# A change to a kernel

A Trainium2 kernel in raw Bass. Each change is traced through the code before it is run; then its result is given, and at the end why.

## The inputs

From the reference program:

~~~python
kernel_name = 'mk_gnn_preln_d1_gnn_r8_2806d4'
_drawn_inputs = setup_inputs
def setup_inputs(seed: int=0):
    np.random.seed(seed)
    _w = jnp.asarray
    def _rec_inputs():
        import jax
        import jax.numpy as jnp
        _gk = jax.random.key(seed)
        x = -0.000202 + 1 * jax.random.normal(jax.random.fold_in(_gk, 1), (12500, 64), jnp.float32)
        src = jax.random.randint(jax.random.fold_in(_gk, 2), (400000,), 0, 12500, jnp.int32)
        dst = jax.random.randint(jax.random.fold_in(_gk, 3), (400000,), 0, 12500, jnp.int32)
        _o = jnp.argsort(dst, stable=True)
        src = src[_o]
        dst = dst[_o]
        return (x, src, dst)
    x, src, dst = _rec_inputs()
    def _L0_gnn_setup():
        import jax, jax.numpy as jnp
        import numpy as np
        N_NODES = 12500
        N_EDGES = 200000
        IN_CH = 64
        OUT_CH = 64
        key = jax.random.key(seed)
        k1, k2, k3, k4 = jax.random.split(key, 4)
        x = jax.random.normal(k1, (N_NODES, IN_CH), dtype=jnp.float32)
        edge_index = jax.random.randint(k2, (2, N_EDGES), 0, N_NODES, dtype=jnp.int64)
        W1 = jax.random.normal(k3, (2 * IN_CH, OUT_CH), dtype=jnp.float32) * (1.0 / np.sqrt(2 * IN_CH))
        b1 = jnp.zeros((OUT_CH,), dtype=jnp.float32)
        W2 = jax.random.normal(k4, (OUT_CH, OUT_CH), dtype=jnp.float32) * (1.0 / np.sqrt(OUT_CH))
        b2 = jnp.zeros((OUT_CH,), dtype=jnp.float32)
        return {'x': x, 'edge_index': edge_index, 'W1': W1, 'b1': b1, 'W2': W2, 'b2': b2}
    _L0_gnn_all = _L0_gnn_setup()
    _L0_gnn_in = {k: v for k, v in _L0_gnn_all.items() if k in ('W1', 'b1', 'W2', 'b2')}
    del _L0_gnn_all
    return {'x': x, 'src': src, 'dst': dst, 'L0_gnn_W1': _L0_gnn_in['W1'], 'L0_gnn_b1': _L0_gnn_in['b1'], 'L0_gnn_W2': _L0_gnn_in['W2'], 'L0_gnn_b2': _L0_gnn_in['b2']}
def setup_inputs(seed=0):
    import zlib
    import numpy as np
    out = dict(_drawn_inputs(seed))
    spreads = {'L0_gnn_b1': (0.0, 0.1), 'L0_gnn_b2': (0.0, 0.1)}
    factors = {}
    for name, (base, spread) in spreads.items():
        noise = np.random.default_rng([zlib.crc32(name.encode()), seed]).standard_normal(out[name].shape)
        drawn = base * np.exp(spread * noise) if base else spread * noise
        out[name] = jnp.asarray(drawn.astype(out[name].dtype))
    for name, factor in factors.items():
        out[name] = (out[name] * factor).astype(out[name].dtype)
    return out
~~~

## The kernel

This version passes the check below. Parts that the changes do not touch are left out, as marked.

~~~python
from contextlib import ExitStack
import concourse.bass as bass
from concourse import mybir
F32 = mybir.dt.float32
BF16 = mybir.dt.bfloat16
I32 = mybir.dt.int32
U32 = mybir.dt.uint32
ALU = mybir.AluOpType
ACT = mybir.ActivationFunctionType
AX_X = mybir.AxisListType.X
FLT_MAX = 3.4028234663852886e38
EPS = 1e-5
P = 128
FP16 = mybir.dt.float16
def edge_conv(nc, x, src, dst, W1, b1, W2, b2, out):
    N, C = x.shape
    E = src.shape[0]
    TILES = E // P
    CHUNK = 12
    RING = 26
    ITERS = TILES // (CHUNK * RING)
    CHUNKS = ITERS * RING
    TAIL = TILES - CHUNKS * CHUNK
    assert E == P * TILES and 0 < TAIL <= 8 and TAIL % 2 == 1
    W = CHUNK * C
    GROUP = 8
    GROUPS = (CHUNK + GROUP - 1) // GROUP
    NP = 125
    NJ = N // NP
    assert NP * NJ == N
    PIECES, PJ = 5, NJ // 5
    BLOCK = 400
    SAMPLES = E // BLOCK
    SCOLS = SAMPLES // NP
    assert SCOLS * NP == SAMPLES
    BLK_RING = 23
    BATCH = 10
    SEARCHES = NJ + 1
    AE_RING = 2
    KEEP = RING // 2
    SQUARES_AT, BLOCKS_AT = RING - 15, RING - 13
    assert RING % AE_RING == 0 and RING % 2 == 0 and BLK_RING * BLOCK <= 13 * W
    ZW, ZREP = 1250, 2
    ZEROS = TILES * C // (ZW * ZREP)
    OUT_OF_RANGE = float(1 << 22)
    OCTET = 8
    PAGES = -(-N // (OCTET * P))
    PARTS = 3
    QUARTER = 32
    assert N - (PAGES - 1) * OCTET * P <= OCTET * QUARTER and PARTS * QUARTER <= P
    SPARED = (9, 15, 20, 25)
    PICKED = [k for k in range(4, RING) if k not in SPARED]
    PICKS = len(PICKED)
    assert PICKS % 2 == 0
    def picks(k):
        return k in PICKED
    def pick_number(i, k):
        return i * PICKS + PICKED.index(k)
    def pick_half(k):
        return PICKED.index(k) % 2
    def gather_tiles(k, tiles=CHUNK):
        return tiles - 1 if picks(k) else tiles
    with ExitStack() as ctx:
        def sb(name, shape, dt=F32):
            return ctx.enter_context(nc.sbuf_tensor(name, shape, dt))
        def psum(name, shape, dt=F32):
            return ctx.enter_context(nc.psum_tensor(name, shape, dt))
        def sem(name):
            return ctx.enter_context(nc.semaphore(name))
        a_table = nc.dram_tensor("a_table", [N, C], F32).ap()
        b_table = nc.dram_tensor("b_table", [N, C], F32).ap()
        a_edges = nc.dram_tensor("a_edges", [E, C], F32).ap()
        states = nc.dram_tensor("states", [E, C], F32).ap()
        rows = sb("rows", [P, RING, W])
        a_fill = sb("a_fill", [P, AE_RING, W])
        state = sb("state", [P, 2, W])
        zt = sb("zt", [P, GROUPS, 512])
        src_idx = sb("src_idx", [P, RING, CHUNK], I32)
        same = sb("same", [P, TILES + CHUNK])
        keep = sb("keep", [P, KEEP, 2, CHUNK])
        dst_all = sb("dst_all", [P, TILES + 1], I32)
# ... lines 82 to 108 left out
        column = marks[:, 2, :, 0:SEARCHES]
# ... lines 110 to 131 left out
        ident_h = sb("ident_h", [P, P], FP16)
        ones_h = sb("ones_h", [P, P], FP16)
        page_keys = sb("page_keys", [P, PAGES], FP16)
        octets = sb("octets", [P, OCTET])
        key_bits = sb("key_bits", [P, 2, 2], I32)
        key_octet = sb("key_octet", [P, 2, 2])
# ... lines 138 to 140 left out
        key_diag = behind[:, 0:P].bitcast(FP16).rearrange("p (s e) -> p s e", s=2)
        key_row = behind[:, P:2 * P].bitcast(FP16).rearrange("p (s e) -> p s e", s=2)
        masked = behind[:, 2 * P:2 * P + OCTET * C].bitcast(F32).rearrange(
            "p (o c) -> p o c", c=C)
        octet_is = behind[:, 2 * P + OCTET * C:].bitcast(F32).rearrange(
            "p (k o) -> p k o", o=OCTET)
# ... lines 147 to 149 left out
        ps_g = psum("ps_g", [P, 2, 512])
        ps_k = ps_s[:, 0:P]
# ... lines 152 to 189 left out
        fill_init = sem("fill_init")
# ... lines 191 to 196 left out
        src_loaded = [sem(f"src_loaded{s}") for s in range(RING // 2)]
        gathered = [sem(f"gathered{s}") for s in range(RING)]
# ... lines 199 to 222 left out
        keys_spread = sem("keys_spread")
        keys_turned = sem("keys_turned")
        keys_ready = sem("keys_ready")
        keys_matched = sem("keys_matched")
        picked = sem("picked")
        chosen = sem("chosen")
        bits_split = sem("bits_split")
        bits_converted = sem("bits_converted")
        octet_masked = sem("octet_masked")
# ... lines 232 to 240 left out
        def at(index, column):
            return bass.IndirectOffsetOnAxis(ap=index[:, column:column + 1], axis=0)
        def pairs(tiles):
            return [(k, min(2, tiles - k)) for k in range(0, tiles, 2)]
        def groups(tiles):
            return [(g, min(GROUP, tiles - g * GROUP)) for g in range((tiles + GROUP - 1) // GROUP)]
        block = ctx.enter_context(nc.Block())
        @block.sync
        def _(sp):
# ... lines 250 to 259 left out
            sp.dma_start(src_idx[:, :, :].rearrange("p r k -> p (r k)"),
                         src_lanes[:, 0:RING * CHUNK]).then_inc(src_first, 16)
            sp.dma_start(dst_all[:, 1:], dst_lanes).then_inc(dst_loaded, 16)
            zero_row = state[:, :, :].rearrange("p s w -> p (s w)")[:, 0:ZW].rearrange(
                "p (r w) -> p r w", r=1).to_broadcast((P, ZREP, ZW))
            sp.wait_ge(zero_row_set, 1)
            store_b = {5 + 2 * q: q for q in range(PIECES)}
            store_a = {18 + q: q for q in range(PIECES)}
            def clear(z, half, turn):
                if turn is not None:
                    sp.wait_ge(zeros_stored[half], turn)
                sp.dma_start(a_lanes[:, bass.ds(z * ZW * ZREP, ZW * ZREP)].rearrange("p (r w) -> p r w", w=ZW),
                             zero_row).then_inc(zeros_stored[half], 16)
            def load_page(g):
                if g == 0:
# ... lines 275 to 288 left out
            BUSY = 50
# ... lines 290 to 304 left out
            with sp.Fori(BUSY // 2, ZEROS // 2) as i:
                for half in range(2):
                    clear(i * 2 + half, half, i * 16)
            for half in range(2):
                sp.wait_ge(zeros_stored[half], 16 * ZEROS // 2)
            sp.wait_ge(a_scattered, 16 * NJ)
            sp.wait_ge(page_part, PAGES * PARTS)
            def load_a(c, k, tiles=CHUNK):
                sp.wait_ge(a_free, c + 1)
                sp.dma_start(a_fill[:, k % AE_RING, 0:tiles * C],
                             a_lanes[:, bass.ds(c * W, tiles * C)]).then_inc(a_loaded[k % AE_RING], 16)
            for k in range(RING // 2):
                sp.sem_inc(src_loaded[k], 32)
            with sp.Fori(0, ITERS - 1) as i:
                for k in range(RING):
                    load_a(i * RING + k, k)
                    sp.wait_ge(gathered[k], (i + 1) * 16 * gather_tiles(k))
                    sp.dma_start(src_idx[:, k, :], src_lanes[:, bass.ds((i * RING + RING + k) * CHUNK, CHUNK)]
                                 ).then_inc(src_loaded[k // 2], 16)
            for k in range(RING):
                load_a((ITERS - 1) * RING + k, k)
                if k == 0:
                    sp.wait_ge(gathered[0], ITERS * 16 * CHUNK)
                    sp.dma_start(src_idx[:, 0, 0:TAIL], src_lanes[:, CHUNKS * CHUNK:TILES]
                                 ).then_inc(src_loaded[0], 16)
            load_a(CHUNKS, RING, TAIL)
            sp.wait_ge(picked, ITERS * PICKS + 2)
            sp.dma_start(xs[0:NP, :, :], x_nodes).then_inc(x_again, 16)
            for g in range(NJ // BATCH):
                sp.wait_ge(out_ready, g + 1)
# ... lines 335 to 338 left out
        def _(pool):
            nc.gpsimd.iota(rank_i[:, :], pattern=[[1, P + 1]], base=0, channel_multiplier=0).then_inc(pool_ranks, 1)
            nc.gpsimd.iota(page_i[:, :], pattern=[[P, PAGES]], base=0, channel_multiplier=1).then_inc(pool_ranks, 1)
            nc.gpsimd.iota(nid_i[0:NP, :], pattern=[[1, SEARCHES]], base=0, channel_multiplier=NJ).then_inc(pool_const, 1)
            nc.gpsimd.memset(ones[:, :], 1.0).then_inc(pool_step, 1)
            nc.gpsimd.memset(ident[:, :], 0.0).then_inc(pool_step, 1)
            nc.gpsimd.iota(lane_i[:, 0:1], pattern=[[0, 1]], base=-1, channel_multiplier=TILES).then_inc(pool_const, 1)
            pool.wait_ge(pool_step, 2)
            nc.gpsimd.affine_select(out=ident[:, :], in_=ident[:, :], compare_op=ALU.not_equal, fill=1.0, base=0,
                                    pattern=[[-1, P]], channel_multiplier=1).then_inc(pool_const, 1)
            def gather_chunk(slot, tiles=CHUNK):
                for t in range(gather_tiles(slot, tiles)):
                    nc.gpsimd.indirect_dma_start(
                        out=rows[:, slot, t * C:(t + 1) * C], out_offset=None,
                        in_=b_table, in_offset=at(src_idx[:, slot, :], t)).then_inc(gathered[slot], 16)
            def search(a, b):
                for j in range(a, min(b, SEARCHES)):
                    if j >= BLK_RING:
                        pool.wait_ge(blk_used, j - BLK_RING + 1)
                    nc.gpsimd.indirect_dma_start(
                        out=blocks[0:NP, j % BLK_RING, :], out_offset=None,
                        in_=dst_blocks, in_offset=at(blk_idx[0:NP, :], j)).then_inc(blk_loaded[j % BLK_RING], 16)
            pool.wait_ge(blk_ready, 1)
            search(0, SEARCHES)
            pool.wait_ge(src_first, 16)
            pool.wait_ge(b_stored, 16 * PIECES)
            for c in range(RING):
                if c == BLOCKS_AT:
                    pool.wait_ge(blk_used, SEARCHES)
                gather_chunk(c)
            pool.wait_ge(lane_idx_ready, 1)
            pool.wait_ge(a_stored, 16 * PIECES)
            pool.wait_ge(scatter_ready, 1)
            for half in range(2):
                pool.wait_ge(zeros_stored[half], 16 * ZEROS // 2)
            nc.gpsimd.indirect_dma_start(
                out=a_fill[:, AE_RING - 1, W - C:W], out_offset=None,
                in_=a_table, in_offset=at(dst_all[:, :], 1)).then_inc(fill_init, 16)
            for j in range(NJ):
                nc.gpsimd.indirect_dma_start(
                    out=a_edges, out_offset=at(first_idx[0:NP, :], j), in_=a_rows[0:NP, j, :], in_offset=None,
                    bounds_check=E - 1, oob_is_err=False).then_inc(a_scattered, 16)
            with pool.Fori(1, ITERS) as i:
                for k in range(RING):
                    pool.wait_ge(z_turned, (i * RING + k - RING + 1) * GROUPS)
                    pool.wait_ge(src_loaded[k // 2], (i + 1) * 32)
                    pool.sem_inc(chunk_open, 1)
                    gather_chunk(k)
            pool.wait_ge(z_turned, (CHUNKS - RING + 1) * GROUPS)
            pool.wait_ge(src_loaded[0], ITERS * 32 + 16)
            gather_chunk(0, TAIL)
            pool.wait_ge(state_stored[0], 16 * (CHUNKS // 2 + 2))
            pool.wait_ge(state_stored[1], 16 * (CHUNKS // 2 + 1))
            nc.gpsimd.indirect_dma_start(
                out=head[:, :], out_offset=None, in_=states, in_offset=at(lane_i, 1)).then_inc(head_loaded, 16)
            pool.wait_ge(head_ready, 1)
            nc.gpsimd.indirect_dma_start(
                out=states, out_offset=at(lane_i, 1), in_=head_new[:, :], in_offset=None).then_inc(head_stored, 16)
            pool.wait_ge(head_stored, 16)
            pool.wait_ge(maxima_preset, 1)
            for j in range(NJ):
                nc.gpsimd.indirect_dma_start(
# ... lines 401 to 403 left out
        def _(act):
            act.dma_start(smp_i[0:NP, :], dst_blocks[:, 0:1].rearrange("(p m) o -> p (m o)", p=NP),
                          allow_slow_non_contiguous=True).then_inc(samples_loaded, 16)
            act.dma_start(dst_all[1:P, 0:1], dst_lanes[0:P - 1, TILES - 1:TILES],
                          allow_slow_non_contiguous=True).then_inc(dst_loaded, 16)
            for h in range(2):
                act.dma_start(w1_raw[h * C:(h + 1) * C, :, :],
                              W1.rearrange("(h c) n -> c h n", h=2)).then_inc(weights_loaded, 16)
            counted = [0]
            def count_blocks(until):
                for j in range(counted[0], until):
                    act.wait_ge(blk_loaded[j % BLK_RING], 16 * (j // BLK_RING + 1))
                    if j >= 2:
                        act.wait_ge(blk_used, j - 1)
                    nc.scalar.activation(junk_act[0:NP, j % 2 * BLOCK:(j % 2 + 1) * BLOCK], blocks[0:NP, j % BLK_RING, :],
                                         ACT.Sign, scale=-1.0, bias=nid_half[0:NP, j:j + 1],
                                         accum_out=below[0:NP, j:j + 1]).then_inc(blk_used, 1)
                counted[0] = until
            def square(q):
                act.wait_ge(centred, q + 1)
                if q >= 1:
                    act.wait_ge(var_ready, q)
                nc.scalar.activation(squares[0:NP, :], xs[0:NP, q * PJ:(q + 1) * PJ, :].rearrange("p j c -> p (j c)"),
                                     ACT.Square).then_inc(squared, 1)
            def deviation(q):
                act.wait_ge(var_ready, q + 1)
                nc.scalar.activation(stat[0:NP, q, 3, :], stat[0:NP, q, 2, :], ACT.Sqrt, scale=1.0 / C,
                                     bias=eps[0:NP, :]).then_inc(sd_ready, 1)
            def evacuate(g):
                if g < NJ // 4:
                    act.wait_ge(ht_ps, g + 1)
                    if g >= 2:
                        act.wait_ge(ab_ps, g - 1)
                    nc.scalar.activation(ht[:, g % 2, 0:2 * NP], ps_t[:, g % 2, 0:2 * NP], ACT.Relu).then_inc(ht_ready, 1)
                if g >= 1:
                    act.wait_ge(a_ready, g)
                    nc.scalar.activation(xs[0:NP, 4 * (g - 1):4 * g, :],
                                         ps_m[0:NP, (g - 1) % 2, :].rearrange("p (j w) -> p j w", j=4)[:, :, C:2 * C],
                                         ACT.Copy).then_inc(b_ready, 1)
            act.wait_ge(consts_set, 1)
            for q in range(PIECES):
# ... lines 445 to 455 left out
            nc.scalar.activation(junk_act[:, 0:TILES], dst_all[:, 1:], ACT.Sign, scale=-1.0, bias=lane[:, 0:1],
                                 accum_out=lane[:, 1:2]).then_inc(first_count, 1)
            def flags(c, k, tiles=CHUNK):
                now = same[:, bass.ds(c * CHUNK, CHUNK)]
                nc.scalar.activation(keep[:, k % KEEP, 0, :], now, ACT.Relu)
                nc.scalar.activation(keep[:, k % KEEP, 1, :], now, ACT.Copy, scale=FLT_MAX).then_inc(keep_ready, 1)
            def step(c, k, i, tiles=CHUNK):
                if tiles == CHUNK:
                    flags(c + 1, k + 1)
                for g, n in groups(tiles):
                    act.wait_ge(z_turned, c * GROUPS + g + 1)
                    full = n // 2 * P
                    last = nc.scalar.activation(zt[:, g, 0:full], ps_t[:, g, 0:full], ACT.Relu)
                    if n % 2:
                        last = nc.scalar.activation(zt[0:C, g, full:full + P], ps_t[0:C, g, full:full + P], ACT.Relu)
                    last.then_inc(relu_done, 1)
                if picks(k + 4) and tiles == CHUNK:
                    n = pick_number(i, k + 4)
                    act.wait_ge(keys_turned, n + 1 + 2)
                    act.wait_ge(keys_matched, n - 1 + 2)
                    nc.scalar.activation(key_row[:, pick_half(k + 4), :], ps_k, ACT.Copy).then_inc(keys_ready, 1)
                act.wait_ge(max_step, c * CHUNK + tiles + 1)
                act.dma_start(state_lanes[:, bass.ds(c * W, tiles * C)], state[:, k % 2, 0:tiles * C]
                              ).then_inc(state_stored[k % 2], 16)
            for g in range(PAGES):
# ... lines 481 to 486 left out
                for t in range(PARTS):
                    if t >= 1:
                        act.wait_ge(page_left, 1 + g * (PARTS - 1) + t)
                    nc.scalar.activation(table[:, g, t, :], page[:, g % 2, :], ACT.Copy).then_inc(page_part, 1)
            act.wait_ge(page_part, PAGES * PARTS)
            for t in range(1, PARTS):
                quarter = slice(t * QUARTER, (t + 1) * QUARTER)
                nc.scalar.activation(table[quarter, PAGES - 1, 0, :], table[quarter, PAGES - 1, t, :],
                                     ACT.Copy).then_inc(table_ready, 1)
            act.wait_ge(same_ready, 1)
            flags(0, 0)
            for half in range(2):
                act.sem_inc(state_stored[half], 16)
            act.sem_inc(keys_ready, 1)
            act.wait_ge(a_scattered, 16 * NJ)
            nc.scalar.activation(a_rows[0:NP, :, :], b2_rows[0:NP, :].rearrange("p (o c) -> p o c", o=1)
                                 .to_broadcast((NP, NJ, C)), ACT.Copy, scale=-1.0).then_inc(maxima_preset, 1)
            with act.Fori(0, ITERS) as i:
                for k in range(RING):
                    step(i * RING + k, k, i)
            step(CHUNKS, 0, ITERS, TAIL)
            act.wait_ge(state_stored[0], 16 * (CHUNKS // 2 + 2))
            act.wait_ge(state_stored[1], 16 * (CHUNKS // 2 + 1))
        @block.tensor
        def _(pe):
            pe.wait_ge(samples_marked, 1)
            for m in range(SCOLS):
                nc.tensor.matmul(ps_s[0:NP, 0:SEARCHES], above[0:NP, m, 0:NP], ones_b[0:NP, :], start=m == 0, stop=False)
                last = nc.tensor.matmul(ps_s[0:NP, 0:SEARCHES], inside[0:NP, m, 0:NP], column[0:NP, m, :],
                                        start=False, stop=m == SCOLS - 1)
            last.then_inc(samples_counted, 1)
            pe.wait_ge(pool_const, 3)
            def turn_h(g):
                if 4 * g % PJ == 0:
                    pe.wait_ge(h_ready, 4 * g // PJ + 1)
                if g >= 2:
                    pe.wait_ge(ht_ready, g - 1)
                for a in range(2):
                    last = nc.tensor.transpose(ps_t[:, g % 2, a * NP:(a + 1) * NP],
                                               xs[0:NP, 4 * g + 2 * a:4 * g + 2 * a + 2, :].rearrange("p j c -> p (j c)"),
                                               ident[0:NP, 0:NP])
                last.then_inc(ht_ps, 1)
            def products(g):
                pe.wait_ge(ht_ready, g + 1)
                if g >= 2:
                    pe.wait_ge(a_ready, g - 1)
                    pe.wait_ge(b_ready, g - 1)
                for a in range(2):
                    last = nc.tensor.matmul(ps_m[0:NP, g % 2, a * 2 * P:(a + 1) * 2 * P], ht[:, g % 2, a * NP:(a + 1) * NP],
                                            w1_diag[:, :, :, :].rearrange("p h w n -> p (h w n)"), start=True, stop=True)
                last.then_inc(ab_ps, 1)
            pe.wait_ge(w1_ready, 4)
            for g in range(NJ // 4 + 1):
                if g < NJ // 4:
                    turn_h(g)
                if g >= 1:
                    products(g - 1)
            pe.wait_ge(blk_ready, 1)
            pe.wait_ge(diag_ready, 1)
            for f in range(2):
                last = nc.tensor.matmul(ps_s[0:C, f * P:(f + 1) * P], ones[:, 0:C], diag[:, f, :], start=True, stop=True)
            last.then_inc(caps_ps, 1)
            pe.wait_ge(w2_loaded, 32)
            pe.wait_ge(a_ready, NJ // 4)
            pe.wait_ge(b_ready, NJ // 4)
            w2_pair = w2_diag[:, :, :].rearrange("p h n -> p (h n)")
            def pick(i, k, pages):
                n = pick_number(i, k)
                half = pick_half(k)
                if pages[0] == 0:
                    pe.wait_ge(keys_matched, n + 1 + 2)
                    pe.wait_ge(chosen, n - 1 + 2)
                for g in pages:
                    for t in range(PARTS if g < PAGES - 1 else 1):
                        last = nc.tensor.matmul(ps_g[:, half, :], key_is[:, half, g, :], table[:, g, t, :],
                                                start=(g, t) == (0, 0), stop=g == PAGES - 1)
                if pages[-1] == PAGES - 1:
                    last.then_inc(picked, 1)
            def step(c, k, i, tiles=CHUNK):
                whole = tiles == CHUNK
                for g, n in groups(tiles):
                    pe.wait_ge(z_ready, c * GROUPS + g + 1)
                    for a, m in pairs(n):
                        t = g * GROUP + a
                        last = nc.tensor.transpose(ps_t[0:m * C, g, a * C:a * C + P],
                                                   rows[:, k, t * C:(t + m) * C], ident[:, :])
                    last.then_inc(z_turned, 1)
                if whole and picks(k + 2):
                    pick(i, k + 2, range(0, 4))
                for g, n in groups(tiles):
                    pe.wait_ge(relu_done, c * GROUPS + g + 1)
                    for a, m in pairs(n):
                        last = nc.tensor.matmul(ps_m[:, g, a * C:(a + m) * C], zt[0:m * C, g, a * C:a * C + P],
                                                w2_pair[0:m * C, 0:m * C], start=True, stop=True)
                    last.then_inc(messages, 1)
                if whole and picks(k + 4):
                    n = pick_number(i, k + 4)
                    pe.wait_ge(keys_spread, n + 1)
                    pe.wait_ge(keys_ready, n + 1)
                    nc.tensor.matmul(ps_k, ones_h[:, :], key_diag[:, pick_half(k + 4), :], start=True, stop=True).then_inc(keys_turned, 1)
                if whole and picks(k + 2):
                    pick(i, k + 2, range(4, PAGES))
            pe.sem_inc(picked, 2)
            pe.sem_inc(keys_turned, 2)
            pe.wait_ge(table_ready, PARTS - 1)
            pe.wait_ge(caps_ready, 1)
            with pe.Fori(0, ITERS) as i:
                for k in range(RING):
                    step(i * RING + k, k, i)
            step(CHUNKS, 0, ITERS, TAIL)
            pe.wait_ge(max_step, CHUNKS * CHUNK + TAIL + 1)
            nc.tensor.transpose(ps_s[0:C, P:2 * P], state[:, 0, (TAIL - 1) * C:TAIL * C], ident[:, :]).then_inc(last_turned, 1)
            pe.wait_ge(carry_ready, 1)
            nc.tensor.transpose(ps_s[:, 2 * P:2 * P + C], carry_cap[:, :], ident[0:C, 0:C]).then_inc(carry_turned, 1)
        @block.vector
        def _(dve):
            steps = [0]
            def link(instruction):
                steps[0] += 1
                instruction.then_inc(dve_step, 1)
                dve.wait_ge(dve_step, steps[0])
# ... lines 608 to 633 left out
            dve.wait_ge(pool_const, 3)
            nc.vector.tensor_scalar(nid_half[0:NP, :], nid_i[0:NP, :], -0.5, None, ALU.add).then_inc(consts_set, 1)
            dve.wait_ge(samples_counted, 1)
            link(nc.vector.tensor_scalar(blk[0:NP, :], ps_s[0:NP, 0:SEARCHES], -1.0, 0.0, ALU.add, ALU.max))
# ... lines 638 to 644 left out
            def piece(q):
                return xs[0:NP, q * PJ:(q + 1) * PJ, :]
            def spread(values):
                return values.rearrange("p (j o) -> p j o", o=1).to_broadcast((NP, PJ, C))
            def centre(q):
                dve.wait_ge(x_loaded[q], 16)
                s = stat[0:NP, q, :, :]
                link(nc.vector.tensor_reduce(s[:, 0, :], piece(q), AX_X, ALU.add))
                link(nc.vector.tensor_scalar(s[:, 1, :], s[:, 0, :], 1.0 / C, None, ALU.mult))
                nc.vector.tensor_tensor(piece(q), piece(q), spread(s[:, 1, :]), ALU.subtract).then_inc(centred, 1)
            def scale(q):
                s = stat[0:NP, q, :, :]
                dve.wait_ge(squared, q + 1)
                nc.vector.tensor_reduce(s[:, 2, :], squares[0:NP, :].rearrange("p (j c) -> p j c", c=C),
                                        AX_X, ALU.add).then_inc(var_ready, 1)
                dve.wait_ge(sd_ready, q + 1)
                link(nc.vector.reciprocal(s[:, 4, :], s[:, 3, :]))
                nc.vector.tensor_tensor(piece(q), piece(q), spread(s[:, 4, :]), ALU.mult).then_inc(h_ready, 1)
# ... lines 663 to 704 left out
            for t in range(1, PARTS):
                quarter = page_keys[t * QUARTER:(t + 1) * QUARTER, PAGES - 1:PAGES]
                nc.vector.tensor_scalar(quarter, quarter, -float(t * QUARTER), None, ALU.add)
            nc.vector.tensor_copy(octets[:, :], rank[:, 0:OCTET]).then_inc(picks_set, 1)
            for g in range(PAGES):
                for t in range(PARTS - 1):
# ... lines 711 to 713 left out
            for half in range(2):
                dve.wait_ge(zeros_stored[half], 16 * ZEROS // 2)
            nc.vector.memset(state[:, 1, W - C:W], -FLT_MAX).then_inc(a_free, AE_RING - 1)
            dve.wait_ge(fill_init, 16)
            dve.wait_ge(a_free, AE_RING - 1)
            dve.wait_ge(picks_set, 1)
            dve.sem_inc(max_step, 1)
# ... lines 721 to 723 left out
            def fill_ready(c, k, i):
                slot = k % AE_RING
                dve.wait_ge(a_loaded[slot], (i * (RING // AE_RING) + k // AE_RING + 1) * 16)
                dve.wait_ge(keep_ready, c + 1)
            def fill(c, k, t):
                slot = k % AE_RING
                if t == 0:
                    before = a_fill[:, (slot - 1) % AE_RING, W - C:W]
                else:
                    before = a_fill[:, slot, (t - 1) * C:t * C]
                    dve.wait_ge(fill_step, c * CHUNK + t)
                if t == 1:
                    dve.sem_inc(a_free, 1)
                here = a_fill[:, slot, t * C:(t + 1) * C]
                nc.vector.scalar_tensor_tensor(here, before, keep[:, k % KEEP, 0, t:t + 1], here,
                                               ALU.mult, ALU.add).then_inc(fill_step, 1)
            def add(c, k, i, tiles=CHUNK):
                dve.wait_ge(fill_step, (c + 1) * CHUNK)
                dve.wait_ge(gathered[k], i * (16 * gather_tiles(k)) + 16 * gather_tiles(k, tiles))
                if picks(k):
                    dve.wait_ge(chosen, pick_number(i, k) + 1 + 2)
                for g, n in groups(tiles):
                    part = slice(g * GROUP * C, (g * GROUP + n) * C)
                    nc.vector.tensor_tensor(rows[:, k, part], rows[:, k, part], a_fill[:, k % AE_RING, part],
                                            ALU.add).then_inc(z_ready, 1)
# ... lines 749 to 758 left out
                nc.vector.scalar_tensor_tensor(state[:, half, t * C:(t + 1) * C], before,
                                               keep[:, k % KEEP, 1, t:t + 1], ps_m[:, g, r * C:(r + 1) * C],
                                               ALU.min, ALU.max).then_inc(max_step, 1)
            def split_src(k, i):
                column = src_idx[:, k, CHUNK - 1:CHUNK]
                dve.wait_ge(src_loaded[k // 2], (i + 1) * 32)
                nc.vector.tensor_scalar(key_bits[:, pick_half(k), 0:1], column, 3, None, ALU.logical_shift_right)
                nc.vector.tensor_scalar(key_bits[:, pick_half(k), 1:2], column, OCTET - 1, None,
                                        ALU.bitwise_and).then_inc(bits_split, 1)
            def convert_bits(k, i):
                dve.wait_ge(bits_split, pick_number(i, k) + 1)
                nc.vector.tensor_copy(key_octet[:, pick_half(k), :], key_bits[:, pick_half(k), :]).then_inc(bits_converted, 1)
            def spread_keys(k, i):
                n = pick_number(i, k)
                dve.wait_ge(bits_converted, n + 1)
                dve.wait_ge(keys_turned, n - 1 + 2)
                nc.vector.tensor_scalar(octet_is[:, k, :], octets[:, :], key_octet[:, pick_half(k), 1:2], None, ALU.is_equal)
                nc.vector.tensor_scalar(key_diag[:, pick_half(k), :], ident_h[:, :], key_octet[:, pick_half(k), 0:1], None,
                                        ALU.mult).then_inc(keys_spread, 1)
            def match_keys(k, i):
                n = pick_number(i, k)
                half = pick_half(k)
                dve.wait_ge(keys_ready, n + 1 + 1)
                dve.wait_ge(picked, n - 1 + 2)
                nc.vector.tensor_tensor(
                    key_is[:, half, :, :],
                    key_row[:, half, :].rearrange("p (o e) -> p o e", o=1).to_broadcast((P, PAGES, P)),
                    page_keys[:, :].rearrange("p (g o) -> p g o", o=1).to_broadcast((P, PAGES, P)),
                    ALU.is_equal).then_inc(keys_matched, 1)
            def mask(k, i):
                n = pick_number(i, k)
                dve.wait_ge(picked, n + 1 + 2)
                dve.wait_ge(keys_spread, n + 1)
                dve.wait_ge(chosen, n + 2)
                nc.vector.tensor_tensor(
                    masked[:, :, :], ps_g[:, pick_half(k), :].rearrange("p (o c) -> p o c", c=C),
                    octet_is[:, k, :].rearrange("p (o c) -> p o c", c=1).to_broadcast((P, OCTET, C)),
                    ALU.mult).then_inc(octet_masked, 1)
            def choose(k, i):
                dve.wait_ge(octet_masked, pick_number(i, k) + 1)
                nc.vector.tensor_reduce(rows[:, k, W - C:W], masked[:, :, :].rearrange("p o c -> p c o"),
                                        AX_X, ALU.add).then_inc(chosen, 1)
            LEAD = 4
            fill_ready(0, 0, 0)
            for t in range(CHUNK):
                fill(0, 0, t)
            with dve.Fori(0, ITERS) as i:
                for k in range(RING):
                    c = i * RING + k
                    add(c, k, i)
                    if picks(k + 4):
                        split_src(k + 4, i)
                    if picks(k + 1):
                        mask(k + 1, i)
                    if picks(k + 4):
                        convert_bits(k + 4, i)
                    if picks(k + 1):
                        choose(k + 1, i)
                    if picks(k + 4):
                        spread_keys(k + 4, i)
                    if picks(k + 3):
                        match_keys(k + 3, i)
                    fill_ready(c + 1, (k + 1) % RING, i + (k + 1) // RING)
                    dve.wait_ge(state_stored[k % 2], (i * (RING // 2) + k // 2 + 1) * 16)
                    for t in range(CHUNK + LEAD):
# ... lines 824 to 827 left out
            add(CHUNKS, 0, ITERS, TAIL)
            dve.wait_ge(state_stored[0], (ITERS * (RING // 2) + 1) * 16)
            for t in range(TAIL):
                maximum(CHUNKS, 0, t)
# ... lines 832 to 846 left out
_INS = ["x", "src", "dst", "L0_gnn_W1", "L0_gnn_b1", "L0_gnn_W2", "L0_gnn_b2"]
def kernel(**inputs):
# ... lines 849 to 854 left out
    for name in _INS:
        a = _np.ascontiguousarray(inputs[name])
        arrays[f"in_{name}_dram"] = a
        args.append(nc.dram_tensor(f"in_{name}_dram", a.shape, _mybir.dt.from_np(a.dtype), kind="ExternalInput").ap())
    shape = arrays["in_x_dram"].shape
    args.append(nc.dram_tensor("out_dram", shape, _mybir.dt.float32, kind="ExternalOutput").ap())
# ... lines 861 to 864 left out
~~~

## The check

Each version is built for the chip and then run in the instruction-level simulator with its race detector on. The run must end, and the outputs must be finite and agree with the reference within bounds. A version can fail by a data race, a semaphore race, a deadlock, NaN or inf, wrong values, a read of memory that it has not written, or a refusal by the build. The simulator fills memory that was never written with NaN and refuses most reads of bytes that still belong to an earlier tile.

## Change 1, to the kernel above

~~~diff
--- before.py
+++ after.py
@@ -48,18 +48,8 @@
     PARTS = 3
     QUARTER = 32
     assert N - (PAGES - 1) * OCTET * P <= OCTET * QUARTER and PARTS * QUARTER <= P
-    SPARED = (9, 15, 20, 25)
-    PICKED = [k for k in range(4, RING) if k not in SPARED]
-    PICKS = len(PICKED)
-    assert PICKS % 2 == 0
-    def picks(k):
-        return k in PICKED
-    def pick_number(i, k):
-        return i * PICKS + PICKED.index(k)
-    def pick_half(k):
-        return PICKED.index(k) % 2
-    def gather_tiles(k, tiles=CHUNK):
-        return tiles - 1 if picks(k) else tiles
+    KEYS_AHEAD, MATCH_AHEAD, PICK_AHEAD, CHOOSE_AHEAD = 4, 3, 2, 1
+    GATHERED = CHUNK - 1
     with ExitStack() as ctx:
         def sb(name, shape, dt=F32):
             return ctx.enter_context(nc.sbuf_tensor(name, shape, dt))
@@ -318,17 +308,19 @@
             with sp.Fori(0, ITERS - 1) as i:
                 for k in range(RING):
                     load_a(i * RING + k, k)
-                    sp.wait_ge(gathered[k], (i + 1) * 16 * gather_tiles(k))
+                    sp.wait_ge(gathered[k], (i + 1) * 16 * GATHERED)
                     sp.dma_start(src_idx[:, k, :], src_lanes[:, bass.ds((i * RING + RING + k) * CHUNK, CHUNK)]
                                  ).then_inc(src_loaded[k // 2], 16)
             for k in range(RING):
                 load_a((ITERS - 1) * RING + k, k)
                 if k == 0:
-                    sp.wait_ge(gathered[0], ITERS * 16 * CHUNK)
+                    sp.wait_ge(gathered[0], ITERS * 16 * GATHERED)
                     sp.dma_start(src_idx[:, 0, 0:TAIL], src_lanes[:, CHUNKS * CHUNK:TILES]
                                  ).then_inc(src_loaded[0], 16)
+                    sp.sem_inc(src_loaded[0], 16)
+                    sp.sem_inc(src_loaded[1], 32)
             load_a(CHUNKS, RING, TAIL)
-            sp.wait_ge(picked, ITERS * PICKS + 2)
+            sp.wait_ge(picked, CHUNKS + PICK_AHEAD + 2)
             sp.dma_start(xs[0:NP, :, :], x_nodes).then_inc(x_again, 16)
             for g in range(NJ // BATCH):
                 sp.wait_ge(out_ready, g + 1)
@@ -346,8 +338,8 @@
             pool.wait_ge(pool_step, 2)
             nc.gpsimd.affine_select(out=ident[:, :], in_=ident[:, :], compare_op=ALU.not_equal, fill=1.0, base=0,
                                     pattern=[[-1, P]], channel_multiplier=1).then_inc(pool_const, 1)
-            def gather_chunk(slot, tiles=CHUNK):
-                for t in range(gather_tiles(slot, tiles)):
+            def gather_chunk(slot, tiles=GATHERED):
+                for t in range(tiles):
                     nc.gpsimd.indirect_dma_start(
                         out=rows[:, slot, t * C:(t + 1) * C], out_offset=None,
                         in_=b_table, in_offset=at(src_idx[:, slot, :], t)).then_inc(gathered[slot], 16)
@@ -368,12 +360,12 @@
                 gather_chunk(c)
             pool.wait_ge(lane_idx_ready, 1)
             pool.wait_ge(a_stored, 16 * PIECES)
+            nc.gpsimd.indirect_dma_start(
+                out=a_fill[:, AE_RING - 1, W - C:W], out_offset=None,
+                in_=a_table, in_offset=at(dst_all[:, :], 1)).then_inc(fill_init, 16)
             pool.wait_ge(scatter_ready, 1)
             for half in range(2):
                 pool.wait_ge(zeros_stored[half], 16 * ZEROS // 2)
-            nc.gpsimd.indirect_dma_start(
-                out=a_fill[:, AE_RING - 1, W - C:W], out_offset=None,
-                in_=a_table, in_offset=at(dst_all[:, :], 1)).then_inc(fill_init, 16)
             for j in range(NJ):
                 nc.gpsimd.indirect_dma_start(
                     out=a_edges, out_offset=at(first_idx[0:NP, :], j), in_=a_rows[0:NP, j, :], in_offset=None,
@@ -385,7 +377,7 @@
                     pool.sem_inc(chunk_open, 1)
                     gather_chunk(k)
             pool.wait_ge(z_turned, (CHUNKS - RING + 1) * GROUPS)
-            pool.wait_ge(src_loaded[0], ITERS * 32 + 16)
+            pool.wait_ge(src_loaded[0], (ITERS + 1) * 32)
             gather_chunk(0, TAIL)
             pool.wait_ge(state_stored[0], 16 * (CHUNKS // 2 + 2))
             pool.wait_ge(state_stored[1], 16 * (CHUNKS // 2 + 1))
@@ -459,7 +451,11 @@
                 now = same[:, bass.ds(c * CHUNK, CHUNK)]
                 nc.scalar.activation(keep[:, k % KEEP, 0, :], now, ACT.Relu)
                 nc.scalar.activation(keep[:, k % KEEP, 1, :], now, ACT.Copy, scale=FLT_MAX).then_inc(keep_ready, 1)
-            def step(c, k, i, tiles=CHUNK):
+            def copy_keys(c, k):
+                act.wait_ge(keys_turned, c + 1 + 2)
+                act.wait_ge(keys_matched, c - 1 + 2)
+                nc.scalar.activation(key_row[:, k % 2, :], ps_k, ACT.Copy).then_inc(keys_ready, 1)
+            def step(c, k, tiles=CHUNK):
                 if tiles == CHUNK:
                     flags(c + 1, k + 1)
                 for g, n in groups(tiles):
@@ -469,11 +465,8 @@
                     if n % 2:
                         last = nc.scalar.activation(zt[0:C, g, full:full + P], ps_t[0:C, g, full:full + P], ACT.Relu)
                     last.then_inc(relu_done, 1)
-                if picks(k + 4) and tiles == CHUNK:
-                    n = pick_number(i, k + 4)
-                    act.wait_ge(keys_turned, n + 1 + 2)
-                    act.wait_ge(keys_matched, n - 1 + 2)
-                    nc.scalar.activation(key_row[:, pick_half(k + 4), :], ps_k, ACT.Copy).then_inc(keys_ready, 1)
+                if tiles == CHUNK:
+                    copy_keys(c + KEYS_AHEAD, k + KEYS_AHEAD)
                 act.wait_ge(max_step, c * CHUNK + tiles + 1)
                 act.dma_start(state_lanes[:, bass.ds(c * W, tiles * C)], state[:, k % 2, 0:tiles * C]
                               ).then_inc(state_stored[k % 2], 16)
@@ -498,13 +491,15 @@
             for half in range(2):
                 act.sem_inc(state_stored[half], 16)
             act.sem_inc(keys_ready, 1)
+            for c in range(KEYS_AHEAD):
+                copy_keys(c, c)
             act.wait_ge(a_scattered, 16 * NJ)
             nc.scalar.activation(a_rows[0:NP, :, :], b2_rows[0:NP, :].rearrange("p (o c) -> p o c", o=1)
                                  .to_broadcast((NP, NJ, C)), ACT.Copy, scale=-1.0).then_inc(maxima_preset, 1)
             with act.Fori(0, ITERS) as i:
                 for k in range(RING):
-                    step(i * RING + k, k, i)
-            step(CHUNKS, 0, ITERS, TAIL)
+                    step(i * RING + k, k)
+            step(CHUNKS, 0, TAIL)
             act.wait_ge(state_stored[0], 16 * (CHUNKS // 2 + 2))
             act.wait_ge(state_stored[1], 16 * (CHUNKS // 2 + 1))
         @block.tensor
@@ -550,19 +545,22 @@
             pe.wait_ge(a_ready, NJ // 4)
             pe.wait_ge(b_ready, NJ // 4)
             w2_pair = w2_diag[:, :, :].rearrange("p h n -> p (h n)")
-            def pick(i, k, pages):
-                n = pick_number(i, k)
-                half = pick_half(k)
+            def turn_keys(c, k):
+                pe.wait_ge(keys_spread, c + 1)
+                pe.wait_ge(keys_ready, c + 1)
+                nc.tensor.matmul(ps_k, ones_h[:, :], key_diag[:, k % 2, :], start=True, stop=True).then_inc(keys_turned, 1)
+            def pick(c, k, pages):
+                half = k % 2
                 if pages[0] == 0:
-                    pe.wait_ge(keys_matched, n + 1 + 2)
-                    pe.wait_ge(chosen, n - 1 + 2)
+                    pe.wait_ge(keys_matched, c + 1 + 2)
+                    pe.wait_ge(chosen, c - 1 + 2)
                 for g in pages:
                     for t in range(PARTS if g < PAGES - 1 else 1):
                         last = nc.tensor.matmul(ps_g[:, half, :], key_is[:, half, g, :], table[:, g, t, :],
                                                 start=(g, t) == (0, 0), stop=g == PAGES - 1)
                 if pages[-1] == PAGES - 1:
                     last.then_inc(picked, 1)
-            def step(c, k, i, tiles=CHUNK):
+            def step(c, k, tiles=CHUNK):
                 whole = tiles == CHUNK
                 for g, n in groups(tiles):
                     pe.wait_ge(z_ready, c * GROUPS + g + 1)
@@ -571,29 +569,29 @@
                         last = nc.tensor.transpose(ps_t[0:m * C, g, a * C:a * C + P],
                                                    rows[:, k, t * C:(t + m) * C], ident[:, :])
                     last.then_inc(z_turned, 1)
-                if whole and picks(k + 2):
-                    pick(i, k + 2, range(0, 4))
+                if whole:
+                    pick(c + PICK_AHEAD, k + PICK_AHEAD, range(0, 4))
                 for g, n in groups(tiles):
                     pe.wait_ge(relu_done, c * GROUPS + g + 1)
                     for a, m in pairs(n):
                         last = nc.tensor.matmul(ps_m[:, g, a * C:(a + m) * C], zt[0:m * C, g, a * C:a * C + P],
                                                 w2_pair[0:m * C, 0:m * C], start=True, stop=True)
                     last.then_inc(messages, 1)
-                if whole and picks(k + 4):
-                    n = pick_number(i, k + 4)
-                    pe.wait_ge(keys_spread, n + 1)
-                    pe.wait_ge(keys_ready, n + 1)
-                    nc.tensor.matmul(ps_k, ones_h[:, :], key_diag[:, pick_half(k + 4), :], start=True, stop=True).then_inc(keys_turned, 1)
-                if whole and picks(k + 2):
-                    pick(i, k + 2, range(4, PAGES))
+                if whole:
+                    turn_keys(c + KEYS_AHEAD, k + KEYS_AHEAD)
+                    pick(c + PICK_AHEAD, k + PICK_AHEAD, range(4, PAGES))
             pe.sem_inc(picked, 2)
             pe.sem_inc(keys_turned, 2)
             pe.wait_ge(table_ready, PARTS - 1)
             pe.wait_ge(caps_ready, 1)
+            for c in range(KEYS_AHEAD):
+                turn_keys(c, c)
+            for c in range(PICK_AHEAD):
+                pick(c, c, range(PAGES))
             with pe.Fori(0, ITERS) as i:
                 for k in range(RING):
-                    step(i * RING + k, k, i)
-            step(CHUNKS, 0, ITERS, TAIL)
+                    step(i * RING + k, k)
+            step(CHUNKS, 0, TAIL)
             pe.wait_ge(max_step, CHUNKS * CHUNK + TAIL + 1)
             nc.tensor.transpose(ps_s[0:C, P:2 * P], state[:, 0, (TAIL - 1) * C:TAIL * C], ident[:, :]).then_inc(last_turned, 1)
             pe.wait_ge(carry_ready, 1)
@@ -739,9 +737,11 @@
                                                ALU.mult, ALU.add).then_inc(fill_step, 1)
             def add(c, k, i, tiles=CHUNK):
                 dve.wait_ge(fill_step, (c + 1) * CHUNK)
-                dve.wait_ge(gathered[k], i * (16 * gather_tiles(k)) + 16 * gather_tiles(k, tiles))
-                if picks(k):
-                    dve.wait_ge(chosen, pick_number(i, k) + 1 + 2)
+                if tiles == CHUNK:
+                    dve.wait_ge(gathered[k], (i + 1) * 16 * GATHERED)
+                    dve.wait_ge(chosen, c + 1 + 2)
+                else:
+                    dve.wait_ge(gathered[k], (ITERS * GATHERED + tiles) * 16)
                 for g, n in groups(tiles):
                     part = slice(g * GROUP * C, (g * GROUP + n) * C)
                     nc.vector.tensor_tensor(rows[:, k, part], rows[:, k, part], a_fill[:, k % AE_RING, part],
@@ -759,45 +759,59 @@
                 nc.vector.scalar_tensor_tensor(state[:, half, t * C:(t + 1) * C], before,
                                                keep[:, k % KEEP, 1, t:t + 1], ps_m[:, g, r * C:(r + 1) * C],
                                                ALU.min, ALU.max).then_inc(max_step, 1)
-            def split_src(k, i):
+            def split_src(c, k, i):
                 column = src_idx[:, k, CHUNK - 1:CHUNK]
                 dve.wait_ge(src_loaded[k // 2], (i + 1) * 32)
-                nc.vector.tensor_scalar(key_bits[:, pick_half(k), 0:1], column, 3, None, ALU.logical_shift_right)
-                nc.vector.tensor_scalar(key_bits[:, pick_half(k), 1:2], column, OCTET - 1, None,
+                nc.vector.tensor_scalar(key_bits[:, k % 2, 0:1], column, 3, None, ALU.logical_shift_right)
+                nc.vector.tensor_scalar(key_bits[:, k % 2, 1:2], column, OCTET - 1, None,
                                         ALU.bitwise_and).then_inc(bits_split, 1)
-            def convert_bits(k, i):
-                dve.wait_ge(bits_split, pick_number(i, k) + 1)
-                nc.vector.tensor_copy(key_octet[:, pick_half(k), :], key_bits[:, pick_half(k), :]).then_inc(bits_converted, 1)
-            def spread_keys(k, i):
-                n = pick_number(i, k)
-                dve.wait_ge(bits_converted, n + 1)
-                dve.wait_ge(keys_turned, n - 1 + 2)
-                nc.vector.tensor_scalar(octet_is[:, k, :], octets[:, :], key_octet[:, pick_half(k), 1:2], None, ALU.is_equal)
-                nc.vector.tensor_scalar(key_diag[:, pick_half(k), :], ident_h[:, :], key_octet[:, pick_half(k), 0:1], None,
+            def convert_bits(c, k):
+                dve.wait_ge(bits_split, c + 1)
+                nc.vector.tensor_copy(key_octet[:, k % 2, :], key_bits[:, k % 2, :]).then_inc(bits_converted, 1)
+            def spread_keys(c, k):
+                dve.wait_ge(bits_converted, c + 1)
+                dve.wait_ge(keys_turned, c - 1 + 2)
+                nc.vector.tensor_scalar(octet_is[:, k, :], octets[:, :], key_octet[:, k % 2, 1:2], None, ALU.is_equal)
+                nc.vector.tensor_scalar(key_diag[:, k % 2, :], ident_h[:, :], key_octet[:, k % 2, 0:1], None,
                                         ALU.mult).then_inc(keys_spread, 1)
-            def match_keys(k, i):
-                n = pick_number(i, k)
-                half = pick_half(k)
-                dve.wait_ge(keys_ready, n + 1 + 1)
-                dve.wait_ge(picked, n - 1 + 2)
+            def match_keys(c, k):
+                half = k % 2
+                dve.wait_ge(keys_ready, c + 1 + 1)
+                dve.wait_ge(picked, c - 1 + 2)
                 nc.vector.tensor_tensor(
                     key_is[:, half, :, :],
                     key_row[:, half, :].rearrange("p (o e) -> p o e", o=1).to_broadcast((P, PAGES, P)),
                     page_keys[:, :].rearrange("p (g o) -> p g o", o=1).to_broadcast((P, PAGES, P)),
                     ALU.is_equal).then_inc(keys_matched, 1)
-            def mask(k, i):
-                n = pick_number(i, k)
-                dve.wait_ge(picked, n + 1 + 2)
-                dve.wait_ge(keys_spread, n + 1)
-                dve.wait_ge(chosen, n + 2)
+            def mask(c, k):
+                dve.wait_ge(picked, c + 1 + 2)
+                dve.wait_ge(keys_spread, c + 1)
+                dve.wait_ge(chosen, c + 2)
                 nc.vector.tensor_tensor(
-                    masked[:, :, :], ps_g[:, pick_half(k), :].rearrange("p (o c) -> p o c", c=C),
+                    masked[:, :, :], ps_g[:, k % 2, :].rearrange("p (o c) -> p o c", c=C),
                     octet_is[:, k, :].rearrange("p (o c) -> p o c", c=1).to_broadcast((P, OCTET, C)),
                     ALU.mult).then_inc(octet_masked, 1)
-            def choose(k, i):
-                dve.wait_ge(octet_masked, pick_number(i, k) + 1)
+            def choose(c, k):
+                dve.wait_ge(octet_masked, c + 1)
                 nc.vector.tensor_reduce(rows[:, k, W - C:W], masked[:, :, :].rearrange("p o c -> p c o"),
                                         AX_X, ALU.add).then_inc(chosen, 1)
+            def prepare_picks(c, k, i, spread=True, match=True, take=True):
+                def ahead(chunks):
+                    return c + chunks, (k + chunks) % RING
+                if spread:
+                    split_src(*ahead(KEYS_AHEAD), i + (k + KEYS_AHEAD) // RING)
+                if take:
+                    mask(*ahead(CHOOSE_AHEAD))
+                if spread:
+                    convert_bits(*ahead(KEYS_AHEAD))
+                if take:
+                    choose(*ahead(CHOOSE_AHEAD))
+                if spread:
+                    spread_keys(*ahead(KEYS_AHEAD))
+                if match:
+                    match_keys(*ahead(MATCH_AHEAD))
+            for c in range(-KEYS_AHEAD, 0):
+                prepare_picks(c, c, 0, match=c >= -MATCH_AHEAD, take=c >= -CHOOSE_AHEAD)
             LEAD = 4
             fill_ready(0, 0, 0)
             for t in range(CHUNK):
@@ -806,18 +820,7 @@
                 for k in range(RING):
                     c = i * RING + k
                     add(c, k, i)
-                    if picks(k + 4):
-                        split_src(k + 4, i)
-                    if picks(k + 1):
-                        mask(k + 1, i)
-                    if picks(k + 4):
-                        convert_bits(k + 4, i)
-                    if picks(k + 1):
-                        choose(k + 1, i)
-                    if picks(k + 4):
-                        spread_keys(k + 4, i)
-                    if picks(k + 3):
-                        match_keys(k + 3, i)
+                    prepare_picks(c, k, i)
                     fill_ready(c + 1, (k + 1) % RING, i + (k + 1) // RING)
                     dve.wait_ge(state_stored[k % 2], (i * (RING // 2) + k // 2 + 1) * 16)
                     for t in range(CHUNK + LEAD):
~~~

### Trace

1. The hunks, in order.
 - Constants: `SPARED`, `PICKED` and the helper functions go; `KEYS_AHEAD, MATCH_AHEAD, PICK_AHEAD, CHOOSE_AHEAD = 4, 3, 2, 1` and `GATHERED = 11` come.
 - sync: `gathered[k]` targets; extra `sem_inc` on `src_loaded[0]` and `[1]`; new `picked` target.
 - gpsimd: 11 gathers per slot; the `fill_init` gather moves above `scatter_ready` and the `zeros_stored` waits; the tail's `src_loaded[0]` target.
 - scalar: `copy_keys(c, k)` in the step, plus four prologue calls; touches `ps_k`, `key_row`, `keys_ready`.
 - tensor: `turn_keys`, `pick`, prologue of four turns then two picks; touches `ps_k`, `ps_g`, `keys_turned`, `picked`.
 - vector: `add` waits; pick functions numbered by chunk; `prepare_picks` with a four-trip prologue.

2. Sizes. TILES = 400000/128 = 3125, 12 × 26 = 312, so ITERS = 10, CHUNKS = 260 and TAIL = 5. PAGES = ceil(12500/1024) = 13. No tensor grows, so there is no space question.

3. Gather counts. Each slot receives 11 × 16 = 176 per round. sync waits `(i + 1) * 16 * GATHERED`: 176, 352, and at the last round 1760. The tail adds 5 × 16, and `add` waits `(ITERS * GATHERED + tiles) * 16` = 1840. These agree.

4. Index counts. `src_loaded[0]` gets 32 from `sem_inc`, then 9 rounds of 2 × 16, giving 320. The tail DMA adds 16 and the new `sem_inc` adds 16, giving 352 = `(ITERS + 1) * 32`. `src_loaded[1]` reaches 352 by its added 32. Chunks 260 to 263 are split at c = 256 to 259 from slots 0 to 3 and wait 352, so the end does not starve. Column 11 of slot 0 holds its old value there, since the tail loads columns 0 to 4; that is a valid index whose picked result falls outside the tail's five tiles.

5. Slot parity. The vector engine passes `(k + chunks) % RING`, while scalar and tensor pass unreduced `k + 4` or `k + 2`. RING is even, so `k % 2` agrees: k = 25 gives 29 % 2 = 1 and 3 % 2 = 1.

6. End of the `picked` count. Prologue picks are 0 and 1; step c picks c + 2 up to 261. That is 262 picks plus the initial 2, or 264. sync waits `CHUNKS + PICK_AHEAD + 2` = 264. The total matches, provided the prologue is crossed.

7. Moved `fill_init` gather. It writes `a_fill[:, 1, W - C:W]` from `a_table`, after `pool.wait_ge(a_stored, 16 * PIECES)`, which covers the table. Its index column `dst_all[:, 1]` was formerly also behind `scatter_ready`. Who increments `lane_idx_ready` is left out, as are any early aliases of `a_fill`, so this place is not decided by the printed lines.

8. Prologue on the vector engine, by hand. `for c in range(-KEYS_AHEAD, 0)` gives:
 - c = -4: split 0, convert 0, spread 0.
 - c = -3: the same for 1, then match 0.
 - c = -2: the same for 2, then match 1.
 - c = -1: split 3, mask 0, convert 3, choose 0, spread 3, match 2.
The `take` flag is `c >= -CHOOSE_AHEAD`, so it is true only in the last. `(k + 4) % 26` is 0 to 3 and the round is `0 + (k + 4) // 26` = 0. Indices are in range.

9. Is the first part of the key chain crossable? `pe.sem_inc(keys_turned, 2)` and `act.sem_inc(keys_ready, 1)` give the bases. Spread 0 waits `keys_turned` 1 and brings `keys_spread` to 1. `turn_keys(0)` waits `keys_spread` 1 and `keys_ready` 1, and brings `keys_turned` to 3. `copy_keys(0)` then brings `keys_ready` to 2. Match 0 waits `keys_ready` 2 and `picked` 1, where 2 stands. Spread 2 waits `keys_turned` 3, which turn 0 gave; `turn_keys(1)` and `turn_keys(2)` follow with `keys_spread` 2 and 3. No cycle up to here; the opening value of `keys_matched` is in lines left out, and the scalar waits are consistent with a base of 2.

10. Does the c = -1 trip cross? After split 3 the vector stream reaches `mask(0, 0)`, whose first line is `dve.wait_ge(picked, c + 1 + 2)`, so it needs `picked` >= 3. The base is `pe.sem_inc(picked, 2)`; the third increment is the end of `pick(0, 0, range(PAGES))`. On the tensor engine that call stands after the whole loop `for c in range(KEYS_AHEAD): turn_keys(c, c)`. The fourth trip, `turn_keys(3, 3)`, waits `pe.wait_ge(keys_spread, c + 1)` with c = 3, so 4. The only printed increment of `keys_spread` is in `spread_keys`, once per chunk; three have happened. The fourth is `spread_keys(3, 3)`, which `prepare_picks` issues after `mask` and `choose` in the same trip.
 The vector stream therefore holds at `picked` = 2 wanting 3, and the tensor stream holds at `keys_spread` = 3 wanting 4. Each needs an instruction behind the other's wait. The overview page of the Trainium skill says each engine runs its own instruction stream and synchronizes through semaphores; a wait is not passed by later work in program order here.

11. Could another increment break it? `picked` is raised only by `last.then_inc(picked, 1)` in `pick` and the base of 2. Its end total of 264 in step 6 leaves no extra increment. For `keys_spread`, the passing code waited `n + 1` with no offset, so its base is zero. The steady loop has no such cycle: step c picks c + 2 in two parts around turn c + 4, while the vector's mask at body c needs only pick c + 1, from the preceding tensor step. The cycle belongs to the prologue and does not depend on timing.

12. Is `src_idx` slot 0 safe from its reload? sync's `load_a(0, 0)` needs `a_free` >= 1, which the `memset` of `state` gives before the prologue. `gathered[0]` >= 176 belongs to the early gathers. sync may then issue the DMA over `src_idx[:, 0, :]` while vector `split_src(0)` reads column 11, released only by `src_loaded[0]` >= 32. No printed wait has sync follow that read. Slot 1 is held by `a_free` >= 2, raised in `fill(0, 0, 1)` after the prologue. In the former code slot 0 was never split, so this hazard is also new. On timing, the split is released by sync's `sem_inc`, ahead of the DMA, so the bytes would probably be read first, yet the pair is unordered.

13. Weighing. Two faults stand: an unordered reload of slot 0 against the first split, and the cycle between `mask(0)` and `turn_keys(3)`. The first could be named by a strict race detector before the stop; the second holds on every schedule, before any main-loop body runs. The forecast is a hang in the prologue, with a data race as the less likely first report.

Verdict before the run: it deadlocks (chance of passing: 2 in 100).

### Result

The version failed with a data race.

~~~text
RaceCondition: Single-core race (core 0)
WRITE(src_idx) without proper synchronization with prior op READ(src_idx) which is DVE instruction #153, but this WRITE is only synchronized with DVE instructions through #151. The current op is SDMA packets on HWDGE queue of SP (qSPDynamicHW) engines 0,1,2,3,4,5,6,7,8,9,10,11,12,13,14,15 (#120 on engine 0).
Prior Instruction I-7451 : DVE TensorScalarPtr out=[dt.int32@key_bits_set+1:[[4, 128], [1, 1]]] in=[dt.int32@src_idx_set+11:[[312, 128], [1, 1]], 7] op0=AluOpType.bitwise_and reverse0=False op1=AluOpType.bypass reverse1=False apply_transpose=False is_tensor_scalar_addr=False is_scalar_tensor_tensor=False is_tensor_tensor_scan=False negate_second_output=False  update:S[bits_split]++1
Current Instruction I-288 :  SP DMACopy out=[dt.int32@src_idx_set:[[312, 128], [1, 12]], R64[SP_bcreg0_lo:SP_bcreg0_hi]] in=[dt.int32@in_src_dram_set:R[SP_tmp_286][[3125, 128], [1, 12]], R64[SP_bcreg0_lo:SP_bcreg0_hi]] queue=qSPDynamicHW mode=Copy oob_is_err=True cce_op=AluOpType.bypass single_packet=False ant_dge_precooked=True  update:S[src_loaded0]+=16
~~~

## Trying a fix

Step 12 found this: SP DMACopy I-288 is slot 0's reload, and DVE #153 is the `bitwise_and` in `split_src`, while SP is synchronized only through #151. SP must wait on `bits_split`. Step 10's cycle stands behind it, so PE must issue pick 0 before `turn_keys(3, 3)`.

~~~diff
--- before.py
+++ after.py
@@ -306,4 +306,5 @@
             for k in range(RING // 2):
                 sp.sem_inc(src_loaded[k], 32)
+            sp.wait_ge(bits_split, KEYS_AHEAD)
             with sp.Fori(0, ITERS - 1) as i:
                 for k in range(RING):
@@ -587,6 +588,6 @@
             for c in range(KEYS_AHEAD):
                 turn_keys(c, c)
-            for c in range(PICK_AHEAD):
-                pick(c, c, range(PAGES))
+                if c >= KEYS_AHEAD - PICK_AHEAD:
+                    pick(c - KEYS_AHEAD + PICK_AHEAD, c - KEYS_AHEAD + PICK_AHEAD, range(PAGES))
             with pe.Fori(0, ITERS) as i:
                 for k in range(RING):
~~~

The four prologue splits need only increments that SP has already issued, so its new wait is crossed and the reload follows their reads. PE now runs turns 0, 1, 2, pick 0, turn 3, pick 1: `picked` reaches 3 before `keys_spread` must reach 4. Counts and space stay unchanged. The remaining risk is left-out aliases of `behind` or `xs`, against earlier prologue writes and keys prepared beyond the last chunk. A pass is likely. Chance of passing: 77 in 100.

The patched version passed the check.

The run confirms that the patched version passes; it was not run on a chip. Both faults are cured: the reload now follows the reads, and the cycle is gone, though no run tested either hunk alone. The wait for 4 on `bits_split` asks more than slot 0's single split needs, and it also holds back the first `load_a`, which has no part in the race. "need only increments that SP has already issued" is false: split 3 also stands behind `spread_keys(2, 2)`, which waits for `keys_turned` 3 from tensor.

## Why change 1 failed

The deciding rule comes from the message: a write must be synchronized with the prior read. `sp.sem_inc(src_loaded[k], 32)` releases the split, but nothing had sync wait for it. In the former kernel slot 0 was gathered with all 12 columns and never split; for picked slots `a_free` >= c + 1, raised in the fill of chunk c - 1, came after the split.

For the cycle the rule is that no stream's wait may need an increment which another stream gives only behind a wait for something later in the first stream. The former kernel had no prologue picks.

On a chip (not run) no semaphore orders the pair either, and the Trainium skill's overview calls unsynced access a real hazard. The head start makes a late read unlikely, so harm is unclear.

The trace in hindsight. Step 13 went wrong. Step 12 had found this pair with the right lines, yet step 13 put the cycle first because it "holds on every schedule". It assumed, without following sync, that a certain hang is met before a race.

The printed code shows the opposite. Up to the reload, the cycle holds vector, tensor and, behind them, scalar's key copies. sync's next waits, `a_scattered`, `page_part`, `a_free` >= 1 and `gathered[0]` >= 176, hang on work outside the cycle: pool's gathers and scatters, scalar's page loop, which stands before its `copy_keys` calls, and vector's `memset`, which stands before the prologue. So sync reaches the reload and the race is raised, while a hang shows only when nothing can move.

Step 12's timing remark could not weigh against a checker that asks for order.

The cycle of step 10 recounts correctly, but no run shows it. The patched version does not have it: its second hunk issues `pick(0, 0, ...)` right after `turn_keys(2, 2)`, which needs `keys_spread` 3 and not 4.

To carry over. When a change adds a second reader of a ring buffer, check that the reload is ordered after that reader too, by its own wait or through others, the first slot of a prologue included. When a cycle and a race both stand, follow the engines outside the cycle to see whether they reach the race before everything stops.
